# A change to a kernel

A Trainium2 kernel in raw Bass for eight cores. Each change is traced through the code before it is run; then its result is given, and at the end why.

## The inputs

From the reference program:

~~~python
kernel_name = 'mk_dlrm_tower_d1_rec_r8_d5b4e5'
~~~

The reference program's inputs, by name, type and shape, before any split over the cores:

~~~text
dense_ctx: float32 [2048, 16]
ids: int32 [2048, 32]
tbl_0: float32 [1000, 32]
tbl_1: float32 [1000, 32]
tbl_2: float32 [1000, 32]
tbl_3: float32 [125000, 32]
tbl_4: float32 [1000, 32]
tbl_5: float32 [125000, 32]
tbl_6: float32 [1000, 32]
tbl_7: float32 [12500, 32]
tbl_8: float32 [1000, 32]
tbl_9: float32 [125000, 32]
tbl_10: float32 [12500, 32]
tbl_11: float32 [12500, 32]
tbl_12: float32 [125000, 32]
tbl_13: float32 [1000, 32]
tbl_14: float32 [12500, 32]
tbl_15: float32 [125000, 32]
tbl_16: float32 [125000, 32]
tbl_17: float32 [12500, 32]
tbl_18: float32 [1250, 32]
tbl_19: float32 [125000, 32]
tbl_20: float32 [1250, 32]
tbl_21: float32 [12500, 32]
tbl_22: float32 [12500, 32]
tbl_23: float32 [1000, 32]
tbl_24: float32 [1250, 32]
tbl_25: float32 [1250, 32]
tbl_26: float32 [1000, 32]
tbl_27: float32 [1250, 32]
tbl_28: float32 [1000, 32]
tbl_29: float32 [1000, 32]
tbl_30: float32 [1250, 32]
tbl_31: float32 [1000, 32]
W_top1: float32 [145, 512]
b_top1: float32 [512]
W_top2: float32 [512, 256]
b_top2: float32 [256]
W_top3: float32 [256, 1]
L0_rec_W0: float32 [128, 1024]
L0_rec_b0: float32 [128]
L0_rec_W1: float32 [128, 2048]
L0_rec_b1: float32 [128]
L0_rec_W2: float32 [1, 2048]
L0_rec_b2: float32 [1]
~~~

## The kernel

This version passes the check below. Parts that the changes do not touch are left out, as marked.

~~~python
import numpy as np
import concourse.bass as bass
from concourse import mybir
from contextlib import ExitStack
F32 = mybir.dt.float32
F32R = mybir.dt.float32r
I32 = mybir.dt.int32
ALU = mybir.AluOpType
ACT = mybir.ActivationFunctionType
AX = mybir.AxisListType
CORES = 8
B, F, D = 2048 // CORES, 32, 32
O = 128
H = O // 2
DENSE, HID1, HID2 = 16, 512, 256
T = 512
SB = T // D
NQ = B // SB
QUAD = 4
NK = NQ // QUAD
REP = 128 // F
ROT_PAIRS = F // REP // 2
GATHERS = SB * F // 128
SHIFT_S, SHIFT_HALF = 4, F // 2
SHIFT0 = [t % 4 + SHIFT_HALF * (t // 4) for t in range(2 * ROT_PAIRS)]
ROT = 2 * ROT_PAIRS
W0_TILES, W1_TILES, W2_TILES = 4, 16, QUAD
W1_SPLIT = W1_TILES // 2 + 2
AHEAD = 2
ALL_SPLIT_FROM, LATE_HI_STEP, LATE_LO_STEP = 14, 11, 12
OWN_STEP, DENSE_STEP = 3, 14
PICKED = [None, 0, 1, ROT // 2, 2, 3]
PICKS = len(PICKED)
PICKED_CHUNKS = 2
ALONE = QUAD + 2
W = GATHERS * D
LAYER1 = [("L1", u, half, 0) for u in range(ROT_PAIRS) for half in range(2)]
STREAM = LAYER1[0:4] + [("L0", 0, 0, 2)] + LAYER1[4:6] + [("L0", 1, 0, 2)] + LAYER1[6:8]
FIRST_STREAMS = {0: LAYER1[0:4] + [("L0", 0, 0, 1)] + LAYER1[4:6] + [("L0", 1, 0, 1)] + LAYER1[6:8],
                 1: (LAYER1[0:4] + [("L0", 0, 0, 1), ("L0", 1, 0, 1)] + LAYER1[4:6] + [("L0", 0, 0, 2), LAYER1[6],
                     ("L0", 1, 0, 2), LAYER1[7]])}
def forms_of(entry):
    kind, u, half, _ = entry
    return "split" if kind == "L1" and half == 1 and u >= 1 else "whole"
P_RING, PART_RING = 8, 4
X_RING, XG_RING, XQ_RING, XREP_RING, DIRECT_RING = 3, 4, 3, 2, 3
LOW_BACK, FIRST_LOW_BACK, FIRST_STEPS = 2, 1, 3
AT_Z0, AT_Z1 = 3, 6
AT_H1LO = {q: 9 if q + AHEAD < NQ else 7 for q in range(1, NQ)}
AT_V = {q: 9 if q + AHEAD < NQ else 7 for q in range(1, NQ - 1)}
LAST_Z2_BY_ACT, LAST_Z2_BY_DVE = (0, 1), (2, 3)
AT_X_MAIN = {(0, 7): 1, (1, 6): 2, (1, 11): 3, **{(q, 9): q + AHEAD for q in range(2, NQ - AHEAD)}}
FIRST_Z0, FIRST_Z1 = {0: 8, 1: 7}, {1: 2}
AT_SPREAD = (0, 8)
Z2_PRODUCT, Z2_SUM, Z2_OUT = (1, 3), (1, 5), (1, 6)
W1_PARTS, W2_PARTS = (0, 1), (0, 7)
TOP_LOAD_STEP = 2
XS_AT = {0: [3], 1: [4], 3: [8], 4: [9], 5: [10, 11], 6: [12], 7: [13], 8: [14], 9: [15]}
XS_LATE = {1: [5], 2: [6], 3: [7]}
XQ_AT = {1: [0, 1, 2, 3], 2: [4, 5], 3: [6], 4: [7], 5: [8, 9], 6: [10, 11], 7: [12], 8: [13], 9: [14], 10: [15]}
def gather_after(q, g):
    if q < QUAD:
        return None if q < 3 else 5 + g
    n = (q - QUAD) * GATHERS + g
    return 12 + 5 * n // 4 if q < 2 * QUAD else 24 + 2 * (n - QUAD * GATHERS)
TO_HID1, TO_HID2 = [(14, 1), (14, 2), (14, 3), (14, 4)], (15, 3)
HID1_OUT, HID2_OUT = {(14, 5): (0, 1), (14, 7): (2, 3)}, (15, 6)
MLP_BLOCKS = [(0, B // 2), (B // 2, B)]
class Slot:
    def __init__(self, entry, step, at):
        self.kind, self.u, self.half, ahead = entry
        self.step, self.at = step, at
        self.late = step >= ALL_SPLIT_FROM and self.u >= 1 and self.half == 0
        self.split = self.late or forms_of(entry) == "split"
        self.q = step + ahead
def all_slots():
    slots = [Slot(e, -1, u) for u, e in enumerate([("L0", 0, 0, 1), ("L0", 1, 0, 1)])]
    for q in range(NQ):
        stream = FIRST_STREAMS.get(q, STREAM if q + AHEAD < NQ else LAYER1)
        slots += [Slot(e, q, at) for at, e in enumerate(stream)]
    part = 0
    for n, x in enumerate(slots):
        x.n = n + 1
        part += x.split
        x.part = part
    return slots
SLOTS = all_slots()
STEPS = {q: [x for x in SLOTS if x.step == q] for q in range(-1, NQ)}
PARTS = [x for x in SLOTS if x.split]
FIRST_L1 = next(x.n for x in SLOTS if x.kind == "L1")
def slot_of(kind, q, u, half=0):
    return next(x for x in SLOTS if (x.kind, x.q, x.u, x.half) == (kind, q, u, half))
def last_of(kind, q):
    return [x for x in SLOTS if (x.kind, x.q) == (kind, q)][-1]
def windows(xs, q, first, rows):
    return bass.AP(tensor=xs.tensor, offset=xs.offset + (2 * F * q + first) * T,
                   ap=[[T, F], [SHIFT_S * T, REP], [1, rows * T]])
def scratch_rows(xs, q, n):
    return bass.AP(tensor=xs.tensor, offset=xs.offset + 2 * F * q * T + GATHERS * D * n,
                   ap=[[T, F], [F * T, 2], [1, GATHERS * D]])
def px_unit(q):
    return q if q < ALONE else ALONE - 1 + q // QUAD
def last_chunk(unit):
    return unit if unit < ALONE else QUAD * (unit - ALONE + 2) - 1
PX_AT = {(0, 4): 1, (1, 4): 2, (1, 10): 3, (2, 8): 4, (3, 8): 5,
         **{(max(QUAD * k, ALONE) - AHEAD, 8): ALONE - 1 + k for k in range(1, NK)}}
def build(nc, table, ids, dense_ctx, w0_d, w0x_d, w1_d, w2_d, bias_d, ones_d, pick_d, spread_d,
          W_top1, wtd_d, b_top1, W_top2, b_top2, W_top3, out):
    ctx = ExitStack()
    with ctx:
        def sb(name, shape, dt=F32):
            return ctx.enter_context(nc.sbuf_tensor(name, shape, dt))
        def ps(name, shape):
            return ctx.enter_context(nc.psum_tensor(name, shape, F32))
        def sem(name):
            return ctx.enter_context(nc.semaphore(name))
        xs = nc.dram_tensor("x_scratch", (NQ, 2 * F, T), F32).ap()
        ids_t = sb("ids_t", [128, NQ * GATHERS + 1], I32)
        idx, base = ids_t[:, 0:NQ * GATHERS], ids_t[:, NQ * GATHERS:NQ * GATHERS + 1]
        XG = sb("XG", [128, XG_RING, GATHERS * D])
        XQ, XQrot = sb("XQ", [128, XQ_RING, T]), sb("XQrot", [128, T])
        xrep = sb("xrep", [128, XREP_RING, T])
        xrot = sb("xrot", [128, X_RING, ROT, T])
        hT_rows = sb("hT_rows", [128, T])
        hT = hT_rows[0:H, :]
        hrep = sb("hrep", [128, 2, 2, T])
        P = sb("P", [128, P_RING, 2, T])
        Phi, Plo = sb("Phi", [128, PART_RING, 2, T], F32R), sb("Plo", [128, PART_RING, 2, T], F32R)
        PX = sb("PX", [128, T])
        PXhi, PXlo = sb("PXhi", [128, 2, T], F32R), sb("PXlo", [128, 2, T], F32R)
        direct = sb("direct", [128, DIRECT_RING, T])
        h1f_rows, h1 = sb("h1f_rows", [128, T]), sb("h1", [128, T], F32R)
        h1f = h1f_rows[0:H, :]
        Qp = sb("Qp", [128, T])
        ones = sb("ones", [128, QUAD])
        z2m = sb("z2m", [128, NK, QUAD, SB // REP, REP])
        feat = sb("feat", [128, B])
        W0xhi, W0xmix = sb("W0xhi", [128, 4, 128], F32R), sb("W0xmix", [128, 128], F32R)
        own_hi, own_mix = sb("own_hi", [128, QUAD, 128], F32R), sb("own_mix", [128, QUAD, 128], F32R)
        W0f, W1f = sb("W0f", [128, W0_TILES, 128]), sb("W1f", [128, W1_TILES, 128])
        split_tiles = W1_TILES - W1_SPLIT
        W1hi, W1lo = sb("W1hi", [128, split_tiles, 128], F32R), sb("W1lo", [128, split_tiles, 128], F32R)
        W2hi, W2lo = sb("W2hi", [128, W2_TILES, 128], F32R), sb("W2lo", [128, W2_TILES, 128], F32R)
        bias = sb("bias", [128, 3])
        b0t, b1t, b2t = (bias[:, n:n + 1] for n in range(3))
        W2f = sb("W2f", [H, 128])
        late_hi, late_lo = sb("late_hi", [128, 6, 128], F32R), sb("late_lo", [128, 6, 128], F32R)
        late_w = W1f[:, 2:8, :]
        wt1, wtz = sb("wt1", [128, HID1]), sb("wtz", [128, HID1])
        wtd, denseT = W0f[:, :, :].rearrange("p t n -> p (t n)"), PX[:, 0:B]
        w0x_sum = wt1[:, :].rearrange("p (t n) -> p t n", n=128)
        w0x_low = wtz[:, 0:2 * 128].rearrange("p (t n) -> p t n", n=128)
        wt2, wt3 = sb("wt2", [128, HID1 // 128, HID2]), sb("wt3", [128, HID2 // 128, 1])
        w0x_flat = wt2[:, :, :].rearrange("p k n -> p (k n)")
        w0x = w0x_flat.rearrange("p (t f n) -> p t f n", t=2, n=128)
        bt1, bt2 = sb("bt1", [128, HID1 // 128]), sb("bt2", [128, HID2 // 128])
        hid1, hid2 = sb("hid1", [128, HID1 // 128, B]), sb("hid2", [128, HID2 // 128, B])
# ... lines 158 to 166 left out
        def pz1(n):
            return banks[:, 3 * (n % 2), :]
        spread_banks = pV, pM
        def by_blocks(a):
            return a.rearrange("p (n c) -> p n c", n=REP)
        def picked_at(chunk, k):
            first = 3 if chunk else QUAD * (k // QUAD)
            return banks[:, first:first + REP, W * (k % QUAD):W * (k % QUAD) + W]
        def piece(chunk, k, n):
            return picked_at(chunk, k)[:, n, :]
        picked_pair = banks[:, 0:REP, W:3 * W].rearrange("p n (t c) -> p t n c", c=W)
        def copy_of(chunk, k):
            return by_blocks(xrep[:, chunk, :] if k == 0 else xrot[:, chunk, PICKED[k], :])
# ... lines 180 to 182 left out
        top_loaded, w1f_loaded = sem("top_loaded"), sem("w1f_loaded")
# ... lines 184 to 186 left out
        h_spread = sem("h_spread")
        w0_sum, w_hi, w_low_rows, w_lo, z2m_zero = (sem("w0_sum"), sem("w_hi"), sem("w_low_rows"), sem("w_lo"),
                                                    sem("z2m_zero"))
        xg_gathered = [sem(f"xg_gathered{r}") for r in range(XG_RING)]
# ... lines 191 to 193 left out
        xrep_loaded = [sem(f"xrep_loaded{r}") for r in range(XREP_RING)]
        early_loaded = [sem(f"early_loaded{r}") for r in range(X_RING)]
        across_loaded, middle_loaded = {2: sem("across_loaded2")}, sem("middle_loaded")
        late_loaded = [sem(f"late_loaded{r}") for r in range(X_RING)]
        h_made = sem("h_made")
        h_loaded = [sem(f"h_loaded{r}") for r in range(2)]
        made = sem("made")
        hi_ready, lo_ready, main_done = sem("hi_ready"), sem("lo_ready"), sem("main_done")
        px_made, pxhi_ready, pxlo_ready = sem("px_made"), sem("pxhi_ready"), sem("pxlo_ready")
        z0_done, z0_read, z1_read = sem("z0_done"), sem("z0_read"), sem("z1_read")
        h1_ready, h1lo_ready, direct_used = sem("h1_ready"), sem("h1lo_ready"), sem("direct_used")
        v_done, q_done, ones_loaded = sem("v_done"), sem("q_done"), sem("ones_loaded")
        z2_sum, z2_ready = sem("z2_sum"), sem("z2_ready")
        hid1_done, hid1_act = sem("hid1_done"), sem("hid1_act")
        hid2_done, hid2_act = sem("hid2_done"), sem("hid2_act")
        y_done, y_copied, stored = sem("y_done"), sem("y_copied"), sem("stored")
        own_made, dense_loaded = sem("own_made"), sem("dense_loaded")
        late_hi_made, late_lo_made = sem("late_hi_made"), sem("late_lo_made")
        hid2_by_dve, y_first_copied = sem("hid2_by_dve"), sem("y_first_copied")
        TOP_LOADS = 6
        def gathered(q):
            return xg_gathered[q % XG_RING], 16 * GATHERS * (q // XG_RING + 1)
        def written(q):
            return xs_written[q % XG_RING], 16 * REP * (q // XG_RING + 1)
        def write_scratch(engine, q, parts):
            engine.wait_ge(*gathered(q))
            for n in parts:
                engine.dma_start(scratch_rows(xs, q, n), XG[F * n:F * n + F, q % XG_RING, :].unsqueeze(1)
                                 .broadcast_to([F, 2, GATHERS * D])).then_inc(xs_written[q % XG_RING], 16)
        def turn(q, ring):
            return 16 * (q // ring + 1)
        def turn_past_picked(q, ring):
            return 16 * len(range(q, PICKED_CHUNKS - 1, -ring))
        def z2_of(rows, k):
            return pV[rows, k % 2, 0:SB // REP * QUAD].rearrange("p (n c) -> p c n", c=QUAD)
        def hid1_psum(blk, m):
            first, end = MLP_BLOCKS[blk]
            n = end - first
            if blk == 0:
                return pM[:, m // 2, n * (m % 2):n * (m % 2) + n]
            return pM[:, m, 0:n] if m < 2 else pz0[:, m % 2, 0:n]
        def hid2_psum(blk, m):
            first, end = MLP_BLOCKS[blk]
            return (pz1(m) if blk else pM[:, m, :])[:, 0:end - first]
        def y_psum(blk):
            first, end = MLP_BLOCKS[blk]
            return (pM if blk else pV)[0:1, blk, 0:end - first]
        block = ctx.enter_context(nc.Block())
        @block.sync
        def _(sp):
            def load_xrep(q):
                if q >= XREP_RING:
                    sp.wait_ge(made, last_of("L0", q - XREP_RING).n)
                    if q - XREP_RING < ALONE:
                        sp.wait_ge(px_made, q - XREP_RING + 1)
                sp.wait_ge(*written(q))
                sp.dma_start(xrep[:, q % XREP_RING, :], xs[q, 0:F, :].unsqueeze(1).broadcast_to([F, REP, T])
                             ).then_inc(xrep_loaded[q % XREP_RING], 16)
            def load_early(q):
                if q >= X_RING:
                    sp.wait_ge(made, slot_of("L1", q - X_RING, 1, 1).n)
                sp.wait_ge(*written(q))
                sp.dma_start(xrot[:, q % X_RING, 0:ROT // 2, :].rearrange("p r t -> p (r t)"),
                             windows(xs, q, SHIFT0[0], ROT // 2)).then_inc(early_loaded[q % X_RING], 16)
            def load_middle(q):
                sp.wait_ge(*written(q))
                sp.dma_start(xrot[:, q % X_RING, 2:ROT // 2, :].rearrange("p r t -> p (r t)"),
                             windows(xs, q, SHIFT0[2], ROT // 2 - 2)).then_inc(middle_loaded, 16)
            def load_across(q):
                sp.wait_ge(*written(q))
                sp.dma_start(xrot[:, q % X_RING, ROT // 2, :], windows(xs, q, SHIFT0[ROT // 2], 1)).then_inc(across_loaded[q], 16)
            def load_late(q):
                if q >= X_RING:
                    sp.wait_ge(made, last_of("L1", q - X_RING).n)
                    if q - X_RING < ALONE:
                        sp.wait_ge(px_made, q - X_RING + 1)
                sp.wait_ge(*written(q))
                first = ROT // 2 + (q < X_RING)
                sp.dma_start(xrot[:, q % X_RING, first:ROT, :].rearrange("p r t -> p (r t)"),
                             windows(xs, q, SHIFT0[first], ROT - first)).then_inc(late_loaded[q % X_RING], 16)
            def load_xq(q):
                k, c = divmod(q, QUAD)
                rows = slice(F * c, F * c + F)
                if k >= XQ_RING:
                    sp.wait_ge(q_done, k - XQ_RING + 1)
                sp.wait_ge(*written(q))
                sp.dma_start(XQ[rows, k % XQ_RING, :], xs[q, 0:F, :]).then_inc(xq_loaded[k % XQ_RING], 16)
                if k >= 1:
                    if k >= 2:
                        sp.wait_ge(px_made, ALONE + k - 1)
                    sp.dma_start(XQrot[rows, :], xs[q, F // 2:F // 2 + F, :]).then_inc(xqrot_loaded, 16)
            def load_top(n):
                to, of = [(wt1[:, :], W_top1[0:128, :]),
                          (wtz[:, :], W_top1[128:129, :].broadcast_to([128, HID1])),
                          (wt2[:, :, :], W_top2.rearrange("(k p) n -> p k n", p=128)),
                          (wt3[:, :, :], W_top3.rearrange("(k p) n -> p k n", p=128)),
                          (bt1[:, :], b_top1.rearrange("(m p) -> p m", p=128)),
                          (bt2[:, :], b_top2.rearrange("(m p) -> p m", p=128))][n]
                sp.dma_start(to, of, allow_slow_non_contiguous=True).then_inc(top_loaded, 16)
            sp.dma_start(ids_t[:, :], ids).then_inc(idx_loaded, 16)
            sp.wait_ge(idx_loaded, 16)
            sp.dma_start(pick_flat, pick_d).then_inc(pick_loaded, 16)
            write_scratch(sp, 0, range(REP))
            sp.dma_start(W1f[:, :, :], w1_d).then_inc(w1f_loaded, 16)
            load_late(0)
            write_scratch(sp, 1, range(REP))
            load_middle(1)
            load_late(1)
            write_scratch(sp, 2, range(REP))
            load_xrep(2)
            load_early(2)
            load_across(2)
            for q in range(NQ):
                if q == DENSE_STEP:
                    sp.wait_ge(main_done, last_of("L0", NQ - 1).n)
                    sp.dma_start(wtd, wtd_d).then_inc(dense_loaded, 16)
                    sp.wait_ge(pxlo_ready, px_unit(NQ - 1) + 1)
# ... lines 311 to 313 left out
                for c in XQ_AT.get(q, []):
                    load_xq(c)
                if q + X_RING < NQ:
                    load_early(q + X_RING)
                    load_xrep(q + X_RING)
                if q == 0:
                    load_late(2)
                for c in XS_LATE.get(q, []):
                    write_scratch(sp, c, range(REP))
                if q + X_RING < NQ:
                    load_late(q + X_RING)
                if 0 <= q - TOP_LOAD_STEP < TOP_LOADS:
                    load_top(q - TOP_LOAD_STEP)
            sp.wait_ge(y_first_copied, 1)
            sp.wait_ge(y_copied, 1)
# ... lines 329 to 331 left out
        def _(pool):
            def gather(q, g):
                if q == PICKED_CHUNKS and g == 0:
                    pool.wait_ge(h_spread, 2)
                if q >= XG_RING and g == 0:
                    pool.wait_ge(*written(q - XG_RING))
                after = gather_after(q, g)
                if after is not None:
                    pool.wait_ge(made, after)
                n = q * GATHERS + g
                nc.gpsimd.indirect_dma_start(XG[:, q % XG_RING, D * g:D * g + D], None, table,
                                             bass.IndirectOffsetOnAxis(ap=idx[:, n:n + 1], axis=0)
                                             ).then_inc(xg_gathered[q % XG_RING], 16)
            pool.wait_ge(idx_ready, 1)
            for q in range(NQ):
                for g in range(GATHERS):
                    gather(q, g)
        @block.vector
        def _(dve):
            def product(x):
                ring = x.n - 1
                if ring >= P_RING:
                    before = SLOTS[ring - P_RING]
                    if before.split:
                        dve.wait_ge(lo_ready, before.part)
                    else:
                        dve.wait_ge(main_done, before.n)
                pair = xrot[:, x.q % X_RING, 2 * x.u:2 * x.u + 2, :]
                if 2 * x.u >= ROT // 2:
                    dve.wait_ge(late_loaded[x.q % X_RING], turn(x.q, X_RING))
                    if x.q in across_loaded:
                        dve.wait_ge(across_loaded[x.q], 16)
                if x.q < PICKED_CHUNKS:
                    if x.q == 0:
                        dve.wait_ge(copied, PICKS if x.kind == "L1" else (1, 3)[x.u])
                    else:
                        dve.wait_ge(copied, PICKS + (3 if (x.kind, x.u) == ("L0", 0) else QUAD))
                        if x.u == 1:
                            dve.wait_ge(middle_loaded, 16)
                elif 2 * x.u < ROT // 2:
                    dve.wait_ge(early_loaded[x.q % X_RING], turn_past_picked(x.q, X_RING))
                if x.kind == "L1" and x.q < len(spread_banks):
                    dve.wait_ge(h_spread, 2 * x.q + x.half + 1)
                    other = spread_banks[x.q][:, x.half, :]
                elif x.kind == "L1":
                    dve.wait_ge(h_loaded[x.q % 2], 32 * (x.q // 2))
                    other = hrep[:, x.q % 2, x.half, :]
                else:
                    other = xrep[:, x.q % XREP_RING, :]
                    if x.q == 0:
                        if x.u == 0:
                            pair = picked_pair
                            other = by_blocks(other).unsqueeze(1).broadcast_to([128, 2, REP, W])
                            nc.vector.tensor_tensor(P[:, ring % P_RING, :, :].rearrange("p t (n c) -> p t n c", n=REP),
                                                    pair, other, ALU.mult).then_inc(made, 1)
                            return
                    elif x.q >= PICKED_CHUNKS:
                        dve.wait_ge(xrep_loaded[x.q % XREP_RING], turn_past_picked(x.q, XREP_RING))
                nc.vector.tensor_tensor(P[:, ring % P_RING, :, :], pair,
                                        other.unsqueeze(1).broadcast_to([128, 2, T]), ALU.mult).then_inc(made, 1)
            def low_part(x):
                if not x.split:
                    return
                dve.wait_ge(hi_ready, x.part)
                whole = P[:, (x.n - 1) % P_RING, :, :]
                r = (x.part - 1) % PART_RING
                nc.vector.tensor_tensor(Plo[:, r, :, :], whole, Phi[:, r, :, :].bitcast(F32),
                                        ALU.subtract).then_inc(lo_ready, 1)
            def px_product(unit):
                if unit >= 1:
                    dve.wait_ge(pxlo_ready, unit)
                if unit < ALONE:
                    if unit == 0:
                        dve.wait_ge(copied, 1)
                        nc.vector.tensor_tensor(by_blocks(PX[:, :]), by_blocks(xrep[:, 0, :]), picked_at(0, QUAD - 1),
                                                ALU.mult).then_inc(px_made, 1)
                        return
                    if unit < PICKED_CHUNKS:
                        dve.wait_ge(copied, PICKS * unit + QUAD)
                    else:
                        if unit in across_loaded:
                            dve.wait_ge(across_loaded[unit], 16)
                        else:
                            dve.wait_ge(late_loaded[unit % X_RING], turn(unit, X_RING))
                        dve.wait_ge(xrep_loaded[unit % XREP_RING], turn_past_picked(unit, XREP_RING))
                    one = xrep[:, unit % XREP_RING, :]
                    other = xrot[:, unit % X_RING, ROT // 2, :]
                else:
                    k = unit - ALONE + 1
                    dve.wait_ge(xqrot_loaded, 16 * QUAD * k)
                    dve.wait_ge(xq_loaded[k % XQ_RING], QUAD * turn(k, XQ_RING))
                    one, other = XQ[:, k % XQ_RING, :], XQrot[:, :]
                nc.vector.tensor_tensor(PX[:, :], one, other, ALU.mult).then_inc(px_made, 1)
            def px_low(unit):
                dve.wait_ge(pxhi_ready, unit + 1)
                nc.vector.tensor_tensor(PXlo[:, unit % 2, :], PX[:, :], PXhi[:, unit % 2, :].bitcast(F32),
                                        ALU.subtract).then_inc(pxlo_ready, 1)
            def h1_low(q):
                dve.wait_ge(h1_ready, q + 1)
                nc.vector.tensor_tensor(h1[H:128, :], h1f, h1[0:H, :].bitcast(F32),
                                        ALU.subtract).then_inc(h1lo_ready, 1)
            def direct_sum(q):
                dve.wait_ge(z0_read, q + 1)
                dve.wait_ge(z1_read, q + 1)
                if q == 0:
                    dve.wait_ge(h_spread, 2 * len(spread_banks))
                nc.vector.tensor_reduce(feat[:, SB * q:SB * q + SB],
                                        direct[:, q % DIRECT_RING, :].rearrange("p (b d) -> p b d", d=D),
                                        AX.X, ALU.add).then_inc(direct_used, 1)
            def z2_product(k):
                if k >= 1:
                    dve.wait_ge(z2_sum, k)
                dve.wait_ge(v_done, QUAD * (k + 1))
                dve.wait_ge(xq_loaded[k % XQ_RING], QUAD * turn(k, XQ_RING))
                nc.vector.tensor_tensor(Qp[:, :], pV[:, k % 2, :], XQ[:, k % XQ_RING, :], ALU.mult).then_inc(q_done, 1)
            dve.wait_ge(idx_loaded, 16)
            nc.vector.tensor_tensor(idx, idx, base.broadcast_to([128, NQ * GATHERS]), ALU.add).then_inc(idx_ready, 1)
            dve.wait_ge(w0_loaded, 16)
            nc.vector.tensor_tensor(W0f[:, :, :], w0a, w0b, ALU.add).then_inc(w0_sum, 1)
            dve.wait_ge(w0x_loaded, 16)
            nc.vector.tensor_tensor(w0x_sum[:, :, :], w0x[:, 0, :, :], w0x[:, 1, :, :], ALU.add).then_inc(w0_sum, 1)
            nc.vector.memset(z2m[:, :, :, :, :], 0.0).then_inc(z2m_zero, 1)
            dve.wait_ge(w_hi, 1)
            nc.vector.tensor_tensor(w0x_low[:, :, :], w0x_sum[:, 0:2, :], W0xhi[:, 0:2, :].bitcast(F32),
                                    ALU.subtract).then_inc(w_low_rows, 1)
            dve.wait_ge(w_low_rows, 1)
            nc.vector.tensor_tensor(W0xmix[:, :], w0x_low[:, 0, :], W0xhi[:, 2, :].bitcast(F32), ALU.add).then_inc(w_lo, 1)
            nc.vector.tensor_tensor(w0x_low[:, 1, :], w0x_low[:, 1, :], W0xhi[:, 3, :].bitcast(F32),
                                    ALU.add).then_inc(w_low_rows, 1)
            product(STEPS[-1][0])
            px_product(0)
            product(STEPS[-1][1])
            px_low(0)
            def w1_low():
                dve.wait_ge(w_hi, 2)
                dve.wait_ge(w1f_loaded, 16)
                nc.vector.tensor_tensor(W1lo[:, :, :], W1f[:, W1_SPLIT:W1_TILES, :], W1hi[:, :, :].bitcast(F32),
                                        ALU.subtract).then_inc(w_lo, 1)
            def w2_low():
                dve.wait_ge(w_hi, 3)
                dve.wait_ge(w2_loaded, 16)
                nc.vector.tensor_tensor(W2lo[:, :, :], w2, W2hi[:, :, :].bitcast(F32), ALU.subtract).then_inc(w_lo, 1)
            order = [x for q in range(NQ) for x in STEPS[q]]
            low_behind = {order.index(x) + (FIRST_LOW_BACK if x.step < FIRST_STEPS else LOW_BACK): x
                          for x in order if x.split}
            for q in range(NQ):
                if q == OWN_STEP:
                    dve.wait_ge(ones_loaded, 16)
                    dve.wait_ge(w_low_rows, 2)
                    for to, of in ((own_mix, w0x_low[:, 1, :]), (own_hi, W0xhi[:, 1, :].bitcast(F32))):
                        nc.vector.tensor_tensor(to[:, :, :], of.unsqueeze(1).broadcast_to([128, QUAD, 128]),
                                                ones[:, :].unsqueeze(2).broadcast_to([128, QUAD, 128]),
                                                ALU.mult).then_inc(own_made, 1)
                if q == LATE_LO_STEP:
                    dve.wait_ge(late_hi_made, 1)
                    nc.vector.tensor_tensor(late_lo[:, :, :], late_w, late_hi[:, :, :].bitcast(F32),
                                            ALU.subtract).then_inc(late_lo_made, 1)
                for x in STEPS[q]:
                    product(x)
                    if order.index(x) in low_behind:
                        low_part(low_behind[order.index(x)])
                    if (q, x.at) == W1_PARTS:
                        w1_low()
                    if (q, x.at) == W2_PARTS:
                        w2_low()
                    if (q, x.at) in PX_AT:
                        px_product(PX_AT[q, x.at])
                    if (q, x.at - 1) in PX_AT:
                        px_low(PX_AT[q, x.at - 1])
                    if q >= 1 and x.at == AT_H1LO[q]:
                        h1_low(q - 1)
                    if q >= 1 and x.at == AT_H1LO[q]:
                        direct_sum(q - 1)
                    if q >= QUAD and (q % QUAD, x.at) == Z2_PRODUCT:
                        z2_product(q // QUAD - 1)
            for n in range(len(order), len(order) + LOW_BACK):
                if n in low_behind:
                    low_part(low_behind[n])
            dve.wait_ge(main_done, last_of("L1", NQ - 1).n)
            nc.vector.tensor_scalar(direct[H:128, (NQ - 1) % DIRECT_RING, :], pz1(NQ - 1)[H:128, :], b1t[H:128, :], 0.0,
                                    ALU.add, ALU.max).then_inc(z1_read, 1)
            direct_sum(NQ - 1)
            z2_product(NK - 1)
            dve.wait_ge(z2_sum, NK)
            for b in LAST_Z2_BY_DVE:
                rows = slice(D * b, D * b + D)
                nc.vector.tensor_scalar(z2m[rows, NK - 1, :, :, b], z2_of(rows, NK - 1), b2t[rows, :], 0.0,
                                        ALU.add, ALU.max).then_inc(z2_ready, 1)
            first, end = MLP_BLOCKS[1]
            dve.wait_ge(y_done, 1)
            nc.vector.tensor_copy(y[:, 0:first], y_psum(0)).then_inc(y_first_copied, 1)
            dve.wait_ge(hid2_done, 4)
            nc.vector.tensor_scalar(hid2[:, 1, first:end], hid2_psum(1, 1), bt2[:, 1:2], 0.0,
                                    ALU.add, ALU.max).then_inc(hid2_by_dve, 1)
        @block.scalar
        def _(act):
            def high_part(x):
                if not x.split:
                    return
                if x.part > PART_RING:
                    act.wait_ge(main_done, PARTS[x.part - 1 - PART_RING].n)
                act.wait_ge(made, x.n)
                whole = P[:, (x.n - 1) % P_RING, :, :]
                nc.scalar.copy(Phi[:, (x.part - 1) % PART_RING, :, :], whole).then_inc(hi_ready, 1)
            def px_high(unit):
                act.wait_ge(px_made, unit + 1)
                if unit >= 2:
                    act.wait_ge(z0_done, last_chunk(unit - 2) + 1)
                nc.scalar.copy(PXhi[:, unit % 2, :], PX[:, :]).then_inc(pxhi_ready, 1)
            def z0_out(q):
                act.wait_ge(z0_done, q + 1)
                if 1 <= q <= len(spread_banks):
                    act.wait_ge(h_spread, 2 * q)
                elif q >= 1:
                    act.wait_ge(h_loaded[(q - 1) % 2], 32 * ((q - 1) // 2))
                nc.scalar.activation(hT, pz0[0:H, q % 2, :], ACT.Relu,
                                     bias=b0t[0:H, :]).then_inc(h_made, 1)
                if q >= DIRECT_RING:
                    act.wait_ge(direct_used, q - DIRECT_RING + 1)
                nc.scalar.activation(direct[0:H, q % DIRECT_RING, :], pz0[H:128, q % 2, :], ACT.Relu,
                                     bias=b0t[H:128, :]).then_inc(z0_read, 1)
            def spread_h(q):
                act.wait_ge(h_made, q + 1)
                if q >= 4:
                    act.wait_ge(made, last_of("L1", q - 2).n)
                for half in range(2):
                    act.dma_start(hrep[:, q % 2, half, :], hT[F * half:F * half + F, :].unsqueeze(1)
                                  .broadcast_to([F, REP, T])).then_inc(h_loaded[q % 2], 16)
            def z1_out(q):
                act.wait_ge(main_done, last_of("L1", q).n)
                z = pz1(q)
                if q + 1 == NQ:
# ... lines 564 to 572 left out
            def z2_out(k, parts=range(REP)):
                act.wait_ge(z2_sum, k + 1)
                if k == 0:
                    act.wait_ge(z2m_zero, 1)
                for b in parts:
                    rows = slice(D * b, D * b + D)
                    nc.scalar.activation(z2m[rows, k, :, :, b], z2_of(rows, k), ACT.Relu,
                                         bias=b2t[rows, :]).then_inc(z2_ready, 1)
# ... lines 581 to 585 left out
            act.wait_ge(w0_sum, 2)
            nc.scalar.copy(W0xhi[:, :, :], w0x_sum[:, :, :]).then_inc(w_hi, 1)
            def copy_picked(chunk, k):
                nc.scalar.copy(copy_of(chunk, k), picked_at(chunk, k)).then_inc(copied, 1)
# ... lines 590 to 602 left out
            act.dma_start(W2f[:, :], w2_d[0:H, W2_TILES - 1, :]).then_inc(w2f_loaded, 16)
            act.dma_start(ones[:, :], ones_d).then_inc(ones_loaded, 16)
            act.wait_ge(pick_done, 3)
            for k in range(QUAD):
                copy_picked(1, k)
            def w2_high():
                act.wait_ge(w2_loaded, 16)
                nc.scalar.copy(W2hi[:, :, :], w2).then_inc(w_hi, 1)
            def hid1_out(blk, parts=range(HID1 // 128)):
                first, end = MLP_BLOCKS[blk]
                for m in parts:
                    act.wait_ge(hid1_done, 4 * blk + (2 * (m // 2) + 2 if blk == 0 else m + 1))
                    nc.scalar.activation(hid1[:, m, first:end], hid1_psum(blk, m), ACT.Relu,
                                         bias=bt1[:, m:m + 1]).then_inc(hid1_act, 1)
            def hid2_out(blk):
                first, end = MLP_BLOCKS[blk]
                for m in (range(HID2 // 128) if blk == 0 else [0]):
                    act.wait_ge(hid2_done, 2 * blk + m + 1)
                    nc.scalar.activation(hid2[:, m, first:end], hid2_psum(blk, m), ACT.Relu,
                                         bias=bt2[:, m:m + 1]).then_inc(hid2_act, 1)
            def last_y_out():
                first, end = MLP_BLOCKS[1]
                act.wait_ge(y_done, 2)
                nc.scalar.copy(y[:, first:end], y_psum(1)).then_inc(y_copied, 1)
            for q in range(NQ):
# ... lines 628 to 630 left out
                for x in STEPS[q]:
                    high_part(x)
                    if (q, x.at) == W2_PARTS:
                        w2_high()
                    if (q, x.at) in PX_AT:
                        px_high(PX_AT[q, x.at])
                    if q < NQ - 1 and x.at == FIRST_Z0.get(q, AT_Z0):
                        z0_out(q + 1)
                        if q + 1 >= len(spread_banks):
                            spread_h(q + 1)
                    if q >= 1 and x.at == FIRST_Z1.get(q, AT_Z1):
                        z1_out(q - 1)
                    if q >= QUAD and (q % QUAD, x.at) == Z2_OUT:
                        z2_out(q // QUAD - 1)
                    if (q, x.at) in HID1_OUT:
                        act.wait_ge(top_loaded, 16 * TOP_LOADS)
                        hid1_out(0, HID1_OUT[q, x.at])
                    if (q, x.at) == HID2_OUT:
                        hid2_out(0)
            z1_out(NQ - 1)
# ... lines 651 to 655 left out
        def _(pe):
            def main(x):
                if x.kind == "L0":
                    acc, full_w = pz0[:, x.q % 2, :], W0f[:, 2 * x.u:2 * x.u + 2, :]
                    opens, closes = x.u == 0, False
                    if opens and x.q >= 2:
                        pe.wait_ge(z0_read, x.q - 1)
                    elif opens:
                        pe.wait_ge(copied, 3)
                else:
                    first = W1_TILES // 2 * x.half + 2 * x.u
                    acc, full_w = pz1(x.q), W1f[:, first:first + 2, :]
                    split = slice(first - W1_SPLIT, first - W1_SPLIT + 2)
                    opens, closes = (x.u, x.half) == (0, 0), x is last_of("L1", x.q)
                    if opens and x.q >= 2:
                        pe.wait_ge(z1_read, x.q - 1)
                    elif opens:
# ... lines 673 to 675 left out
                if x.split:
# ... lines 677 to 685 left out
                    for t in range(2):
                        nc.tensor.matmul(acc, lo_w[:, t, :], Phi[:, r, t, :], start=opens and t == 0, stop=False)
                        nc.tensor.matmul(acc, hi_w[:, t, :], Phi[:, r, t, :], start=False, stop=False)
                    pe.wait_ge(lo_ready, x.part)
                    for t in range(2):
                        last = nc.tensor.matmul(acc, hi_w[:, t, :], Plo[:, r, t, :], start=False,
                                                stop=closes and t == 1)
                else:
                    pe.wait_ge(made, x.n)
                    for t in range(2):
                        last = nc.tensor.matmul(acc, full_w[:, t, :], P[:, (x.n - 1) % P_RING, t, :],
                                                start=opens and t == 0, stop=closes and t == 1)
                last.then_inc(main_done, 1)
            def x_main(q):
                pe.wait_ge(pxlo_ready, px_unit(q) + 1)
                acc, r = pz0[:, q % 2, :], px_unit(q) % 2
                mix_w, hi_w = W0xmix[:, :], W0xhi[:, 0, :]
                if q >= ALONE:
                    if q == ALONE:
                        pe.wait_ge(own_made, 2)
                    mix_w, hi_w = own_mix[:, q % QUAD, :], own_hi[:, q % QUAD, :]
                nc.tensor.matmul(acc, mix_w, PXhi[:, r, :], start=False, stop=False)
                nc.tensor.matmul(acc, hi_w, PXlo[:, r, :], start=False, stop=True).then_inc(z0_done, 1)
            def layer2(q):
# ... lines 710 to 715 left out
                pe.wait_ge(h1lo_ready, q + 1)
                if c == 0 and k >= 2:
                    pe.wait_ge(z2_ready, REP * (k - 1))
                nc.tensor.matmul(pV[:, k % 2, :], W2lo[:, c, :], h1[:, :], start=c == 0, stop=False)
                nc.tensor.matmul(pV[:, k % 2, :], W2hi[:, c, :], h1[:, :], start=False,
                                 stop=c == QUAD - 1).then_inc(v_done, 1)
            def layer2_sum(k):
                if k == 0:
                    pe.wait_ge(ones_loaded, 16)
                pe.wait_ge(q_done, k + 1)
                for n in range(SB // REP):
                    last = nc.tensor.matmul(pV[:, k % 2, QUAD * n:QUAD * n + QUAD], Qp[:, 128 * n:128 * n + 128],
                                            ones[:, :], start=True, stop=True)
                last.then_inc(z2_sum, 1)
            def to_hid1(blk, part=0):
# ... lines 731 to 733 left out
                def dense(m):
                    nc.tensor.matmul(hid1_psum(blk, m), wtd[:, 128 * m:128 * m + 128], denseT[:, first:end],
                                     start=True, stop=False)
                def features(m):
                    nc.tensor.matmul(hid1_psum(blk, m), wt1[:, 128 * m:128 * m + 128], feat[:, first:end],
                                     start=False, stop=False)
                def layer2_sums(m):
                    nc.tensor.matmul(hid1_psum(blk, m), wtz[:, 128 * m:128 * m + 128], z2,
                                     start=False, stop=True).then_inc(hid1_done, 1)
# ... lines 743 to 769 left out
            def to_hid2(blk):
                first, end = MLP_BLOCKS[blk]
                if blk == 1:
                    pe.wait_ge(z1_read, NQ)
                for k in range(HID1 // 128):
                    pe.wait_ge(hid1_act, 4 if blk == 0 else 4 + k + 1)
                    for m in range(HID2 // 128):
                        last = nc.tensor.matmul(hid2_psum(blk, m), wt2[:, k, 128 * m:128 * m + 128],
                                                hid1[:, k, first:end], start=k == 0, stop=k == 3)
                        if k == 3:
                            last.then_inc(hid2_done, 1)
            def to_y(blk):
                first, end = MLP_BLOCKS[blk]
                if blk == 0:
                    pe.wait_ge(hid2_act, 2)
                    pe.wait_ge(z2_ready, REP * (NK - 1))
                for k in range(HID2 // 128):
                    if blk == 1:
                        pe.wait_ge(*((hid2_act, 3), (hid2_by_dve, 1))[k])
                    last = nc.tensor.matmul(y_psum(blk), wt3[:, k, :], hid2[:, k, first:end],
                                            start=k == 0, stop=k == 1)
                last.then_inc(y_done, 1)
            pe.wait_ge(pick_loaded, 16)
            pe.wait_ge(*gathered(0))
            def pick(chunk, ks):
                for k in ks:
                    for n in range(REP):
                        rows = slice(F * n, F * n + F)
                        last = nc.tensor.matmul(piece(chunk, k, n), pick_w[rows, k, :], XG[rows, chunk, :],
                                                start=True, stop=True)
                last.then_inc(pick_done, 1)
# ... lines 801 to 809 left out
            def spread_rows(q):
                pe.wait_ge(h_made, q + 1)
                for half in range(2):
                    nc.tensor.matmul(spread_banks[q][:, half, :], spread[:, half, :], hT,
                                     start=True, stop=True).then_inc(h_spread, 1)
# ... lines 815 to 818 left out
            for q in range(NQ):
                for x in STEPS[q]:
                    main(x)
                    if (q, x.at) in AT_X_MAIN:
                        x_main(AT_X_MAIN[q, x.at])
                    if (q, x.at) == AT_SPREAD:
                        spread_rows(1)
                    if x.at == AT_V.get(q):
                        if q == 1:
                            pe.wait_ge(w_lo, 3)
                        layer2(q - 1)
                    if q >= QUAD and (q % QUAD, x.at) == Z2_SUM:
                        layer2_sum(q // QUAD - 1)
                    if (q, x.at) in TO_HID1:
                        to_hid1(0, TO_HID1.index((q, x.at)))
                    if (q, x.at) == TO_HID2:
                        to_hid2(0)
            to_hid1(1)
            to_hid2(1)
            to_y(1)
def rotations():
    i, s = np.divmod(np.arange(128), REP)
    return (i[:, None] + np.array(SHIFT0)[None, :] + SHIFT_S * s[:, None]) % F
def laid_out(inputs):
# ... lines 843 to 859 left out
    for k in range(PICKS):
        of = np.arange(128) // REP if k == 0 else m[:, PICKED[k]]
        for n in range(REP):
            pick[F * n + of, k, np.arange(128)] = 1
    spread = np.zeros((H, 2, 128), np.float32)
    for half in range(2):
# ... lines 866 to 871 left out
    shared = {"table": np.concatenate(tables), "w1": w1, "w2": w2,
              "w0": np.concatenate([w0a, w0b], axis=1).reshape(128, -1), "w0x": w0x.transpose(2, 0, 1, 3).reshape(128, -1),
              "pick": pick.reshape(128, -1), "spread": spread.reshape(H, -1), "ones": np.kron(np.eye(QUAD, dtype=np.float32), np.ones((F, 1), np.float32)),
              "bias": np.stack([np.broadcast_to(np.asarray(inputs["L0_rec_b" + n]), 128) for n in "012"], axis=1)}
    for name in ("W_top1", "b_top1", "W_top2", "b_top2", "W_top3"):
        shared[name] = np.asarray(inputs[name])
# ... lines 878 to 881 left out
    base = np.broadcast_to(np.tile(first_row, REP).astype(ids.dtype)[:, None], (CORES, 128, 1))
# ... lines 883 to 887 left out
def kernel(**inputs):
# ... lines 889 to 892 left out
    d = {name: nc.dram_tensor("in_" + name, a.shape, mybir.dt.from_np(a.dtype), kind="ExternalInput").ap()
         for name, a in {**shared, **own[0]}.items()}
    out = nc.dram_tensor("y_out", (B, 1), F32, kind="ExternalOutput").ap()
    build(nc, d["table"], d["ids"], d["dense"], d["w0"], d["w0x"], d["w1"], d["w2"], d["bias"], d["ones"], d["pick"], d["spread"],
          d["W_top1"], d["wtd"], d["b_top1"], d["W_top2"], d["b_top2"], d["W_top3"], out)
    maps = [{"in_" + name: a for name, a in {**shared, **mine}.items()} for mine in own]
# ... lines 899 to 901 left out
~~~

## The check

Each version is built for the chip and then run in the instruction-level simulator with its race detector on. The run must end, and the outputs must be finite and agree with the reference within bounds. A version can fail by a data race, a semaphore race, a deadlock, NaN or inf, wrong values, a read of memory that it has not written, or a refusal by the build. The simulator fills memory that was never written with NaN and refuses most reads of bytes that still belong to an earlier tile.

## Change 1, to the kernel above

~~~diff
--- before.py
+++ after.py
@@ -28,7 +28,7 @@
 W1_SPLIT = W1_TILES // 2 + 2
 AHEAD = 2
 ALL_SPLIT_FROM, LATE_HI_STEP, LATE_LO_STEP = 14, 11, 12
-OWN_STEP, DENSE_STEP = 3, 14
+OWN_AT, DENSE_STEP = (4, 2), 14
 PICKED = [None, 0, 1, ROT // 2, 2, 3]
 PICKS = len(PICKED)
 PICKED_CHUNKS = 2
@@ -37,8 +37,8 @@
 LAYER1 = [("L1", u, half, 0) for u in range(ROT_PAIRS) for half in range(2)]
 STREAM = LAYER1[0:4] + [("L0", 0, 0, 2)] + LAYER1[4:6] + [("L0", 1, 0, 2)] + LAYER1[6:8]
 FIRST_STREAMS = {0: LAYER1[0:4] + [("L0", 0, 0, 1)] + LAYER1[4:6] + [("L0", 1, 0, 1)] + LAYER1[6:8],
-                 1: (LAYER1[0:4] + [("L0", 0, 0, 1), ("L0", 1, 0, 1)] + LAYER1[4:6] + [("L0", 0, 0, 2), LAYER1[6],
-                     ("L0", 1, 0, 2), LAYER1[7]])}
+                 1: [LAYER1[0], ("L0", 0, 0, 1), ("L0", 1, 0, 1), LAYER1[3], LAYER1[1], LAYER1[2], LAYER1[4], LAYER1[5],
+                     ("L0", 0, 0, 2), LAYER1[6], ("L0", 1, 0, 2), LAYER1[7]]}
 def forms_of(entry):
     kind, u, half, _ = entry
     return "split" if kind == "L1" and half == 1 and u >= 1 else "whole"
@@ -49,12 +49,12 @@
 AT_H1LO = {q: 9 if q + AHEAD < NQ else 7 for q in range(1, NQ)}
 AT_V = {q: 9 if q + AHEAD < NQ else 7 for q in range(1, NQ - 1)}
 LAST_Z2_BY_ACT, LAST_Z2_BY_DVE = (0, 1), (2, 3)
-AT_X_MAIN = {(0, 7): 1, (1, 6): 2, (1, 11): 3, **{(q, 9): q + AHEAD for q in range(2, NQ - AHEAD)}}
-FIRST_Z0, FIRST_Z1 = {0: 8, 1: 7}, {1: 2}
+AT_X_MAIN = {(0, 7): 1, (1, 2): 2, (1, 11): 3, **{(q, 9): q + AHEAD for q in range(2, NQ - AHEAD)}}
+FIRST_Z0, FIRST_Z1 = {0: 8, 1: 4}, {1: 2}
 AT_SPREAD = (0, 8)
 Z2_PRODUCT, Z2_SUM, Z2_OUT = (1, 3), (1, 5), (1, 6)
 W1_PARTS, W2_PARTS = (0, 1), (0, 7)
-TOP_LOAD_STEP = 2
+TOP_LOAD_STEP = 5
 XS_AT = {0: [3], 1: [4], 3: [8], 4: [9], 5: [10, 11], 6: [12], 7: [13], 8: [14], 9: [15]}
 XS_LATE = {1: [5], 2: [6], 3: [7]}
 XQ_AT = {1: [0, 1, 2, 3], 2: [4, 5], 3: [6], 4: [7], 5: [8, 9], 6: [10, 11], 7: [12], 8: [13], 9: [14], 10: [15]}
@@ -90,6 +90,8 @@
 FIRST_L1 = next(x.n for x in SLOTS if x.kind == "L1")
 def slot_of(kind, q, u, half=0):
     return next(x for x in SLOTS if (x.kind, x.q, x.u, x.half) == (kind, q, u, half))
+def last_early(q):
+    return max(x.n for x in SLOTS if (x.kind, x.q) == ("L1", q) and 2 * x.u < ROT // 2)
 def last_of(kind, q):
     return [x for x in SLOTS if (x.kind, x.q) == (kind, q)][-1]
 def windows(xs, q, first, rows):
@@ -102,7 +104,7 @@
     return q if q < ALONE else ALONE - 1 + q // QUAD
 def last_chunk(unit):
     return unit if unit < ALONE else QUAD * (unit - ALONE + 2) - 1
-PX_AT = {(0, 4): 1, (1, 4): 2, (1, 10): 3, (2, 8): 4, (3, 8): 5,
+PX_AT = {(0, 4): 1, (1, 2): 2, (1, 10): 3, (2, 8): 4, (3, 8): 5,
          **{(max(QUAD * k, ALONE) - AHEAD, 8): ALONE - 1 + k for k in range(1, NK)}}
 def build(nc, table, ids, dense_ctx, w0_d, w0x_d, w1_d, w2_d, bias_d, ones_d, pick_d, spread_d,
           W_top1, wtd_d, b_top1, W_top2, b_top2, W_top3, out):
@@ -251,7 +253,7 @@
                              ).then_inc(xrep_loaded[q % XREP_RING], 16)
             def load_early(q):
                 if q >= X_RING:
-                    sp.wait_ge(made, slot_of("L1", q - X_RING, 1, 1).n)
+                    sp.wait_ge(made, last_early(q - X_RING))
                 sp.wait_ge(*written(q))
                 sp.dma_start(xrot[:, q % X_RING, 0:ROT // 2, :].rearrange("p r t -> p (r t)"),
                              windows(xs, q, SHIFT0[0], ROT // 2)).then_inc(early_loaded[q % X_RING], 16)
@@ -462,6 +464,13 @@
             px_product(0)
             product(STEPS[-1][1])
             px_low(0)
+            def own_tiles():
+                dve.wait_ge(ones_loaded, 16)
+                dve.wait_ge(w_low_rows, 2)
+                for to, of in ((own_mix, w0x_low[:, 1, :]), (own_hi, W0xhi[:, 1, :].bitcast(F32))):
+                    nc.vector.tensor_tensor(to[:, :, :], of.unsqueeze(1).broadcast_to([128, QUAD, 128]),
+                                            ones[:, :].unsqueeze(2).broadcast_to([128, QUAD, 128]),
+                                            ALU.mult).then_inc(own_made, 1)
             def w1_low():
                 dve.wait_ge(w_hi, 2)
                 dve.wait_ge(w1f_loaded, 16)
@@ -475,13 +484,6 @@
             low_behind = {order.index(x) + (FIRST_LOW_BACK if x.step < FIRST_STEPS else LOW_BACK): x
                           for x in order if x.split}
             for q in range(NQ):
-                if q == OWN_STEP:
-                    dve.wait_ge(ones_loaded, 16)
-                    dve.wait_ge(w_low_rows, 2)
-                    for to, of in ((own_mix, w0x_low[:, 1, :]), (own_hi, W0xhi[:, 1, :].bitcast(F32))):
-                        nc.vector.tensor_tensor(to[:, :, :], of.unsqueeze(1).broadcast_to([128, QUAD, 128]),
-                                                ones[:, :].unsqueeze(2).broadcast_to([128, QUAD, 128]),
-                                                ALU.mult).then_inc(own_made, 1)
                 if q == LATE_LO_STEP:
                     dve.wait_ge(late_hi_made, 1)
                     nc.vector.tensor_tensor(late_lo[:, :, :], late_w, late_hi[:, :, :].bitcast(F32),
@@ -490,6 +492,8 @@
                     product(x)
                     if order.index(x) in low_behind:
                         low_part(low_behind[order.index(x)])
+                    if (q, x.at) == OWN_AT:
+                        own_tiles()
                     if (q, x.at) == W1_PARTS:
                         w1_low()
                     if (q, x.at) == W2_PARTS:
~~~

### Trace

1. Hunks in order.
 - `OWN_STEP` becomes `OWN_AT = (4, 2)`: own_mix, own_hi, own_made.
 - `FIRST_STREAMS[1]` is reordered: slots of step 1, P, Phi/Plo rings, made, main_done.
 - `AT_X_MAIN` moves x_main(2) from (1,6) to (1,2): pz0 bank 0, z0_done.
 - `FIRST_Z0[1]` goes from 7 to 4: z0_out(2) and spread_h(2), hT, direct, hrep.
 - `TOP_LOAD_STEP` goes from 2 to 5: wt1, wtz, wt2, wt3, bt1, bt2.
 - `last_early` is added and used in `load_early`: xrot rows 0..3.
 - `PX_AT` moves unit 2 from (1,4) to (1,2): PX, PXhi, PXlo.
 - The own-tile block moves into `own_tiles()`, called inside the slot loop.

2. Slot numbers. Step -1 has n=1,2 and step 0 has n=3..12. Step 1 is now: 13 L1(0,0), 14 L0 u0 q2, 15 L0 u1 q2, 16 L1(1,1), 17 L1(0,1), 18 L1(1,0), 19 L1(2,0), 20 L1(2,1), 21 L0 u0 q3, 22 L1(3,0), 23 L0 u1 q3, 24 L1(3,1). The count stays 12, so later steps keep their numbers. Splits are n=6, 9, 12 (parts 1–3) and n=16, 20, 24 (parts 4–6). `opens` holds for n=13 and `closes` for n=24, first and last in pz1(1); the split n=16 in second place runs with `start=False`. The sum over tiles is unchanged.

3. Does `load_early(4)` overwrite rows still to be read? The old condition named slot (1,1), now n=16, while n=17 and n=18 still read rows 0..3 of xrot slot 1. `last_early(1)` takes the maximum over u=0,1, which is 18. For every other step the maximum is (1,1), as before. The L0 readers of chunk 1 are n=7 and 10. Covered.

4. Data for the first slots of step 1. n=13 waits `copied` and h_spread 3; n=16 needs h_spread 4 and middle_loaded 16. Both spreads come from spread_rows(1) at PE (0,8), fed by z0_out(1) at ACT (0,8), fed by x_main(1) at PE (0,7). n=14 and 15 wait early_loaded[2] ≥ 16·len(range(2,1,-3)) = 16 and xrep_loaded[0] ≥ 16. Those loads are issued before the sync loop; gather(2) needs only h_spread 2 and no `made` value. No need points forward into step 1.

5. px unit 2 at (1,2). It waits pxlo_ready 2 (px_low(1) ran at (0,5)), across_loaded[2] 16 and xrep_loaded[0] 16. PX is free, because px_low(1) waited for px_high(1). px_high(2) on ACT at (1,2) waits px_made 3 and `z0_done` ≥ last_chunk(0)+1 = 1, which frees PXhi slot 0. px_low(2) runs at (1,3) after product 16 and waits pxhi_ready 3. ACT's earlier slots at 0..2 are not split, and z1_out(0) comes after px_high in that slot.

6. Can PE x_main(2) at (1,2) close a cycle? It waits pxlo_ready 3. DVE before that point: n=13 waits main_done 5, n=14 lo_ready 1, n=15 main_done 7, n=16 main_done 8; low_part(12) at n=13 waits hi_ready 3. All come from step 0, so PE is released. PE then takes n=16, needing hi_ready 4 and lo_ready 4. ACT reaches high_part(16) at (1,3) after z1_out(0), whose visible wait is main_done 12. DVE runs low_part(16) after n=17, index 14 in `order`; n=17 itself waits lo_ready 2. The remaining reuse waits are n=18 main_done 10, n=19 main_done 11, n=20 lo_ready 3, n=21..23 main_done 13..15, n=24 lo_ready 4. Each points backward.

7. z0_out(2) at ACT (1,4) needs z0_done 3, given by PE at (1,2), and h_spread 4, which frees hT. ACT has already issued high_part(16), so PE's next slot is fed too. direct slot 2 is at its first use, and hrep slot 0 takes its first h; L1 of q=2 waits h_loaded[0] ≥ 32. PSUM: n=14 opens pz0[:,0] after z0_read 1, and q=4 will wait z0_read 3. While ACT reads pz0[:,0], PE's next L0 goes to pz0[:,1], guarded by z0_read 2. Each index spans 512 fp32, a whole 2 KiB bank as the Trainium skill's PSUM page gives it, so the two readers and writers sit in different banks. The bank declarations are left out.

8. Rings after the move. Part 5 (n=20) waits main_done 6 before reusing Phi slot 0; low_part(20) follows through hi_ready 5. `load_xrep(4)` waits made ≥ 15 and px_made 3, so both the L0 products and px_product(2) have read xrep slot 0. `load_late(5)` waits px_made 3 and last L1 of step 2. px_product(3) at (1,10) waits pxlo_ready 3, late_loaded[0] 32 and xrep_loaded[1] 16; their loads wait made 12 and made 10, already reached.

9. Sync and pool queues. gather(4,g) waits made 12..15, and gather(5,g) 17..20. `load_early(4)` waits made 18; DVE reaches 18 without anything sync issues from `load_early(4)` on. n=21 needs chunk 3, loaded at sync q=0 behind made 6, 10 and 12. No loop.

10. Own tiles. x_main(6) at (4,9) is the first user, behind own_made 2; DVE makes the tiles at (4,2), before its own (4,9). The low rows lie in wtz, and `load_top(1)` overwrites wtz with no wait of its own. Is it now too early? It issues at sync q = 6, after load_late(9), which waits `made` for the last L1 slot of step 6. The Trainium skill's PSUM page states that the VectorE queue is strict FIFO, and its VectorE page that the next op does not start until the pipe empties; a step-6 product's increment therefore follows the step-4 reads. Had the loads stayed at 2, wtz would have been loaded at q=3, before (4,2); both constants moved together. w0x_low row 1 was finished long before, under w_low_rows 2. Operands are those of the removed block, and its two waits travel with it.

11. Top loads now issue at q=5..10, six of them, within 16 steps. ACT waits `top_loaded` 96 at (14,5); PE reads in to_hid1 from step 14 (its opening waits are left out). wt1 and wt2 lose their early-weight readers far earlier. DENSE_STEP is unchanged.

12. AT_H1LO and AT_V at (1,9) keep their places: h1_low(0) needs z1_out(0) at ACT (1,2), and layer2(0) overwrites pV after h1lo_ready 1, behind all step-0 products. Left-out lines in z1_out, layer2, main, to_hid1, kernel and laid_out are not guessed at.

13. Weighing: no fault was met. The riskiest new access is `load_early(4)` over rows that n=17 and 18 still read, closed by `sp.wait_ge(made, last_early(q - X_RING))`; next is the wtz overwrite, closed by load_late(9)'s `made` wait. The forecast is a pass.

Verdict before the run: it passes the check (chance of passing: 90 in 100).

### Result

The version passed the check.

## Why change 1 passed

A near version failed with a data race:

~~~text
RaceCondition: Single-core race (core 0)
READ(wtz) without proper synchronization with prior op WRITE(wtz) that updates top_loaded to 32, but this READ only waited on top_loaded >= 0. The prior op is SDMA packets on HWDGE queue of SP (qSPDynamicHW) engines 0,1,2,3,4,5,6,7,8,9,10,11,12,13,14,15 (#69 on engine 0).
Prior Instruction I-179 :  SP DMACopy out=[dt.float32@wtz_set:[[512, 128], [1, 512]]] in=[dt.float32@in_W_top1_set+65536:[[0, 128], [1, 512]]] queue=qSPDynamicHW mode=Copy oob_is_err=True cce_op=AluOpType.bypass single_packet=False ant_dge_precooked=True  update:S[top_loaded]+=16
[cut]
~~~

From that version to this one:

~~~diff
--- before.py
+++ after.py
@@ -55,5 +55,5 @@
 Z2_PRODUCT, Z2_SUM, Z2_OUT = (1, 3), (1, 5), (1, 6)
 W1_PARTS, W2_PARTS = (0, 1), (0, 7)
-TOP_LOAD_STEP = 2
+TOP_LOAD_STEP = 5
 XS_AT = {0: [3], 1: [4], 3: [8], 4: [9], 5: [10, 11], 6: [12], 7: [13], 8: [14], 9: [15]}
 XS_LATE = {1: [5], 2: [6], 3: [7]}
~~~

The change moves the `own_tiles()` reads of `w0x_low[:, 1, :]` from the head of step 3 to `OWN_AT = (4, 2)`. `w0x_low` is a view of `wtz`, and `load_top(1)` overwrites `wtz` with no wait of its own. Its only protection is program order behind earlier waits on the sync queue.

With `TOP_LOAD_STEP = 5` it issues at q = 6, after `load_late(9)`, whose `sp.wait_ge(made, last_of("L1", q - X_RING).n)` names step 6. Semaphores cover the gap: `own_made` 2 releases x_main(6) at (4, 9); `z0_done` releases z0_out(6), then `spread_h(6)`; `h_loaded[0]` 96 gates the step-6 L1 products that raise `made`.

With 2, the load issues at q = 3, behind a wait for step 3's last L1 only, and the step-4 reads race it. The message shows that write: `wtz` from `W_top1`, raising `top_loaded` to 32, the second load. The reader's id is cut; it is likely the `own_mix` product.

The kernel before the change also had 2. It was safe because its reads stood at the start of step 3, ahead of the step-3 products awaited.

The rule comes from code and message: a view's last read must be ordered before the reload. No chip run is shown.

The trace in hindsight. The forecast was right. Step 10 decided it: it put `load_top(1)` at q = 6 behind `load_late(9)`, and said that with 2 "wtz would have been loaded at q=3, before (4,2)", the race the near version's run reported.

One support in step 10 is too strong: "the next op does not start until the pipe empties". The VectorE page adds that a next op which is not held starts earlier. FIFO order and the `own_made` to `h_loaded` chain, which the step did not give, carry the conclusion.

The other numbers recount: slots 13 to 24, `last_early(1)` = 18, gather waits 12 to 15 and 17 to 20, top loads at q = 5 to 10. Steps 7, 11 and 12 touch left-out lines and say so. The pass settles the doubts about cycles and reused rings for the simulator only.

To carry over. When a read of an aliased buffer moves to a later step, find the load that reuses the buffer and recheck which step the waits ahead of it on its queue cover; if none of them covers the moved read, give the load a wait of its own or move its issue step too.
